# A change to a kernel

A Trainium2 kernel in raw Bass. Each change is traced through the code before it is run; then its result is given, and at the end why.

## The inputs

From the reference program:

~~~python
kernel_name = 'mk_cond_seq_d4_seqx_r2_ca15e9'
~~~

The reference program's inputs, by name, type and shape:

~~~text
x: float32 [2, 2048, 512]
itok_B_34_63: int32 [2]
fside_Bx16xSxS_0: float32 [2, 16, 2048, 2048]
itok_B_0_7: int32 [2]
condB_safetyscore: float32 [2]
itok_B_0_15: int32 [2]
mask_Bx1xSxS_bk0: bool [2, 1, 2048, 2048]
L0_cond_W_ada: float32 [512, 1024]
L0_cond_b_ada: float32 [1024]
L0_cond_Wq: float32 [512, 512]
L0_cond_bq: float32 [512]
L0_cond_Wk: float32 [512, 512]
L0_cond_bk: float32 [512]
L0_cond_Wv: float32 [512, 512]
L0_cond_bv: float32 [512]
L0_cond_Wo: float32 [512, 512]
L0_cond_bo: float32 [512]
L0_cond_W1: float32 [512, 2048]
L0_cond_b1: float32 [2048]
L0_cond_W2: float32 [2048, 512]
L0_cond_b2: float32 [512]
L0_cond_g2: float32 [512]
L0_cond_beta2: float32 [512]
L1_cond_Wi: float32 [8, 512, 2048]
L1_cond_bi: float32 [8, 2048]
L1_cond_Wo: float32 [8, 2048, 512]
L1_cond_bo: float32 [8, 512]
L1_cond_gamma: float32 [8, 512]
L1_cond_beta: float32 [8, 512]
L2_cond_U: float32 [512, 32]
L2_cond_V: float32 [512, 32]
L2_cond_safety_bias: float32 [512]
L2_cond_gate_w1: float32 [128, 512]
L2_cond_gate_b1: float32 [128]
L2_cond_gate_w2: float32 [1, 128]
L2_cond_gate_b2: float32 [1]
L2_cond_resp_w: float32 [512, 32]
L2_cond_resp_b: float32 [512]
L3_cond_down_W: float32 [128, 512]
L3_cond_down_b: float32 [128]
L3_cond_up_W: float32 [512, 128]
L3_cond_up_b: float32 [512]
L3_cond_expert_W: float32 [16, 128, 128]
L3_cond_expert_b: float32 [16, 128]
L3_cond_domain_emb: float32 [16, 128]
L3_cond_ln_gamma: float32 [512]
L3_cond_ln_beta: float32 [512]
~~~

## The kernel

This version passes the check below. Parts that the changes do not touch are left out, as marked.

~~~python
from contextlib import ExitStack
import numpy as np
import concourse.bass as bass
from concourse import mybir
ALU = mybir.AluOpType
ACT = mybir.ActivationFunctionType
F32 = mybir.dt.float32
F32R = mybir.dt.float32r
BF16 = mybir.dt.bfloat16
U8 = mybir.dt.uint8
I32 = mybir.dt.int32
RADD = bass.bass_isa.ReduceOp.add
P = 128
CH = 512
TPC = CH // P
# ... lines 16 to 20 left out
    def __init__(self, sem, early=0, unit=1):
        self.sem, self.early, self.unit = sem, early, unit
        self.head_start = early * unit
    def at(self, k):
        return (k + 1 + self.early) * self.unit
def sweep(eng, count, emit, head=0, tail=0, extra=0):
# ... lines 27 to 51 left out
def exists(n, count):
    return not isinstance(n, int) or 0 <= n < count
# ... lines 54 to 56 left out
    def sb(self, name, shape, dtype=F32):
        return self.ctx.enter_context(self.nc.sbuf_tensor(name, shape, dtype))
    def ps(self, name, shape, dtype=F32):
        return self.ctx.enter_context(self.nc.psum_tensor(name, shape, dtype))
    def sem(self, name):
        self.sems.append(self.nc.alloc_semaphore(name=name))
        return self.sems[-1]
    def count(self, name, early=0, unit=1):
        return Count(self.sem(name), early, unit)
# ... lines 66 to 78 left out
    return None if index is None else eng.value_load(index[0], min_val=0, max_val=index[1] - 1)
def layer_stats(dve, st, mv, x):
    for t in range(TPC):
        dve.bn_stats(st[:, t, :], x[:, t, :])
    dve.drain()
    for t in range(TPC):
        dve.bn_aggr(mv[:, t, :], st[:, t, :])
    dve.drain()
def project(nc, d, s, ident, batches, seq, dim, heads):
    KT = dim // P
    HD = dim // heads
    NCB = seq // CH
# ... lines 91 to 99 left out
    with Kit(nc) as k:
# ... lines 101 to 104 left out
        shift = k.sb("shift", [P, batches, dim])
# ... lines 106 to 126 left out
        st = k.sb("st", [P, TPC, 6])
        mv = k.sb("mv", [P, TPC, 2])
        sd = k.sb("sd", [P, TPC])
        rstd = k.sb("rstd", [P, TPC])
        xT = [k.sb(f"xT{j}", [P, 2, KT, CH], F32R) for j in range(2)]
# ... lines 132 to 141 left out
        w_hi, w_lo = k.count("p_w_hi"), k.count("p_w_lo")
        x_in = [k.count(f"p_x_in{j}", unit=16) for j in range(2)]
# ... lines 144 to 147 left out
        var_ready, sd_ready = k.count("p_var_ready"), k.count("p_sd_ready")
# ... lines 149 to 155 left out
        raw = [xin[:, 1].rearrange("p t n -> p (t n)"), xm[:, 1].rearrange("p t n -> p (t n)"), full[:].rearrange("p j n -> p (j n)")]
        flat = [[h[:].rearrange("p c n -> p (c n)") for h in pair] for pair in w]
        with nc.Block() as block:
# ... lines 159 to 211 left out
            def _(pe):
                def turn(n, i):
                    if i == 0:
                        pe.wait_ge(xm_ready.sem, xm_ready.at(n))
                    if n * TPC + i >= 2:
                        pe.wait_ge(lo_ready.sem, lo_ready.at(n * TPC + i - 2))
                    for c in range(KT):
                        last = pe.transpose(turned[:, i % 2, c, :], xm[:, n % 2, i, c * P:(c + 1) * P], ident[:])
                    last.then_inc(tile_turned.sem, 1)
# ... lines 221 to 259 left out
            def _(act):
                def root(n):
                    act.wait_ge(var_ready.sem, var_ready.at(n))
                    act.activation(sd[:], rstd[:], ACT.Sqrt).then_inc(sd_ready.sem, 1)
# ... lines 264 to 304 left out
            def _(dve):
                def stats(n):
                    dve.wait_ge(x_in[n % 2].sem, x_in[n % 2].at(n // 2))
                    layer_stats(dve, st, mv, xin[:, n % 2])
                    dve.tensor_scalar(rstd[:], mv[:, :, 1], 1e-5, None, ALU.add).then_inc(var_ready.sem, 1)
                def normalise(n):
                    dve.wait_ge(sd_ready.sem, sd_ready.at(n))
                    dve.reciprocal(rstd[:], sd[:])
                    dve.drain()
                    if n >= 2:
                        dve.wait_ge(xb_ready.sem, xb_ready.at(n - 2))
                    for i in range(TPC):
                        dve.tensor_scalar(xm[:, n % 2, i, :], xin[:, n % 2, i, :], mv[:, i, 0:1], rstd[:, i:i + 1], ALU.subtract, ALU.mult)
                def scale(n):
                    dve.drain()
                    for i in range(TPC):
                        dve.tensor_tensor(xm[:, n % 2, i, :], xm[:, n % 2, i, :], scale1[:, n // NCB, :], ALU.mult)
                def move(n):
                    dve.drain()
                    for i in range(TPC):
                        last = dve.tensor_tensor(xm[:, n % 2, i, :], xm[:, n % 2, i, :], shift[:, n // NCB, :], ALU.add)
                    last.then_inc(xm_ready.sem, 1)
# ... lines 327 to 415 left out
def attend(nc, d, s, ident, wo, sums, batches, seq, dim, heads):
    KT = dim // P
    NT = seq // P
    HD = dim // heads
    HG = P // HD
# ... lines 421 to 423 left out
    n_heads = n_it * HG
    GH = NT * HG
    MM = 512
    CT = 4
# ... lines 428 to 440 left out
    UNITS = (2, 4, 4, 4)
    first_unit = [sum(UNITS[:c]) for c in range(LOADS)]
    assert LOADS == HG and groups % 2 == 0
    with Kit(nc) as k:
# ... lines 445 to 449 left out
        probsT = k.sb("probsT", [P, sum(UNITS), CT, P])
# ... lines 451 to 454 left out
        ps_t = k.ps("ps_t", [P, 3, 512])
# ... lines 456 to 464 left out
        qk_done, scored, exp_done = k.count("qk_done"), k.count("scored"), k.count("exp_done")
        turned_act, turned_dve = k.count("turned_act"), k.count("turned_dve")
        moved_act, moved_dve = k.count("moved_act"), k.count("moved_dve")
        pv_done = k.sem("pv_done")
        ctx_ready = k.count("ctx_ready")
        ctx_out = [k.count(f"ctx_out{j}", unit=16) for j in range(2)]
        def pv_at(p):
# ... lines 472 to 477 stand in the diff
            @block.sync
            def _(sp):
# ... lines 480 to 538 left out
            def _(pe):
                def qk(n, s, gp, new_group, pair, body):
# ... lines 541 to 545 left out
                    if new_group and j == 0:
                        pe.wait_ge(k_in[gp][h].sem, k_in[gp][h].at(pair))
# ... lines 548 to 555 left out
                    last.then_inc(qk_done.sem, 1)
                def turn(n, slot, c, bank):
                    for i in range(CT):
# ... lines 559 to 577 stand in the diff
                        return
                    if 0 in parts and exists(p - PV_LAG - HG, n_heads):
                        pe.wait_ge(ctx_ready.sem, ctx_ready.at(p - PV_LAG - HG))
                    if isinstance(p, int) and p >= n_heads + 2:
                        pe.wait_ge(moved_dve.sem, moved_dve.at(2 * n_heads - 1))
                    if new_group and s == PV_LAG and 0 in parts:
                        pe.wait_ge(v_in[gp].sem, v_in[gp].at(pair))
                    for i in range(CT):
                        for c in parts:
                            m = s - PV_LAG - c
                            h = m % HG
                            buf = 1 - gp if new_group and m < 0 else gp
                            kt = c * CT + i
                            last = pe.matmul(ps_pv[h * HD:(h + 1) * HD, 0:P], values[:, buf, kt, h * HD:(h + 1) * HD],
# ... lines 592 to 597 stand in the diff
                        turn_most(p - 2, (s - 2) % SLOTS)
                    pv(p, s, gp, new_group, pair)
                    if exists(p - 2, n_heads):
                        turn_last(p - 2, (s - 2) % SLOTS)
                def group(pair, gp):
                    bodies = GH // BODY
                    base = (pair * 2 + gp) * bodies
# ... lines 605 to 618 left out
            def _(dve):
                def score(n):
# ... lines 621 to 626 left out
                    if n >= HG:
                        dve.wait_ge(exp_done.sem, exp_done.at(n - HG))
                    dve.tensor_tensor_reduce(out=part, in0=ps_s[:], in1=part, scale=-1.0, scalar=-LOW, op0=ALU.add, op1=ALU.min,
                                             accum_out=neg_top[:, n % HG:n % HG + 1]).then_inc(scored.sem, 1)
                def move(n, c, bank):
                    dve.wait_ge(turned_dve.sem, turned_dve.at(2 * n + c - 2))
                    if n >= UNITS[c]:
                        dve.wait_ge(pv_done, pv_at(n - UNITS[c] + PV_LAG + c))
                    dve.tensor_copy(probsT[:, unit(n, c)], ps_t[:, bank].rearrange("p (i m) -> p i m", m=P)).then_inc(moved_dve.sem, 1)
                dve.tensor_copy(ident16[:], ident[:]).then_inc(ident16_ready, 1)
                dve.wait_ge(wo_hi, 1)
                dve.tensor_tensor(wo[1][:], probsT[:, 0:KT].rearrange("p c i m -> p c (i m)"), wo[0][:].bitcast(F32), ALU.subtract)\
                   .then_inc(wo_lo, 1)
                score(0)
# ... lines 641 to 647 stand in the diff
            def _(act):
                def exp(n):
                    part = scores[:, n % SLOTS]
                    act.wait_ge(scored.sem, scored.at(n))
# ... lines 652 to 661 stand in the diff
                    act.wait_ge(pv_done, pv_at(n + PV_LAG + LOADS - 1))
                    if h == 0 and it >= 2:
                        act.wait_ge(ctx_out[it % 2].sem, ctx_out[it % 2].at(it // 2 - 1))
                    act.activation(ctxT[rows, it % 2], ps_pv[rows, 0:P], ACT.Copy).then_inc(ctx_ready.sem, 1)
                act.wait_ge(wo_in, 16)
                act.activation(wo[0][:], probsT[:, 0:KT].rearrange("p c i m -> p c (i m)"), ACT.Copy).then_inc(wo_hi, 1)
                for n in range(n_heads + PV_LAG + LOADS - 1):
                    if 0 <= n - 6 < n_heads:
                        context(n - 6)
                    if n < n_heads:
                        exp(n)
                    if n == 1:
                        act.wait_ge(wo_lo, 1)
# ... lines 675 to 681 stand in the diff
    HG = P // HD
    NG = heads // HG
    n_tiles = batches * NT
# ... lines 685 to 705 stand in the diff
        ctx_in = [k.count(f"ctx_in{j}", unit=16) for j in range(CTX)]
        x0_in = [k.count(f"x0_in{j}", unit=16) for j in range(ROWS)]
        x1_out = [k.count(f"x1_out{j}", unit=16) for j in range(ROWS)]
        inv_ready = k.sem("inv_ready")
# ... lines 710 to 716 stand in the diff
                return w1[side][:, 2 * h:2 * h + 2, q * QF * P:(q + 1) * QF * P]
            return w2[side][:, q * QF + 2 * h:q * QF + 2 * h + 2, :]
        def raw_view(piece):
            q, i, h = piece // 4, piece // 2 % 2, piece % 2
            if i == 0:
# ... lines 722 to 728 stand in the diff
                def load_ctx(u):
                    if u >= CTX:
                        sp.wait_ge(normal_ready.sem, normal_ready.at(u - CTX))
                    sp.dma_start(ctx[:, u % CTX], ctx_v[u]).then_inc(ctx_in[u % CTX].sem, 16)
                def load_rows(u):
                    if u >= ROWS:
                        sp.wait_ge(x1_out[u % ROWS].sem, x1_out[u % ROWS].at(u // ROWS - 1))
                    sp.dma_start(x[:, u % ROWS], x0_v[u]).then_inc(x0_in[u % ROWS].sem, 16)
                def store(u):
# ... lines 738 to 752 stand in the diff
                    if u >= 2:
# ... lines 754 to 759 stand in the diff
            def _(pe):
                def spread_inv(u):
                    pe.wait_ge(wide_ready.sem, wide_ready.at(u))
                    if u >= SPREAD:
                        pe.wait_ge(normal_ready.sem, normal_ready.at(u - SPREAD))
                    for g in range(NG):
                        last = pe.transpose(spread[:, u % SPREAD, g, :], wide[:, u % 2, g, :], ident[:])
# ... lines 767 to 769 left out
                for u in range(n_tiles):
                    pe.wait_ge(lo_ready.sem, lo_ready.at(u))
                    if u >= OUT:
                        pe.wait_ge(x1_ready.sem, x1_ready.at(u - OUT))
# ... lines 774 to 780 left out
            def _(act):
                def widen(u):
# ... lines 783 to 785 left out
                    act.activation(wide[:, u % 2].rearrange("p g (h e) -> p g h e", e=HD),
                                   inv_v[:, b, :, t, :].unsqueeze(3).broadcast_to([P, NG, HG, HD]), ACT.Copy).then_inc(wide_ready.sem, 1)
                def high(u):
# ... lines 789 to 791 left out
                    act.activation(cT[u % 2][0][:], normal[:, u % 2], ACT.Copy).then_inc(hi_ready.sem, 1)
# ... lines 793 to 796 left out
                for u in range(n_tiles):
                    if u + 1 < n_tiles:
# ... lines 799 to 807 stand in the diff
                    dve.wait_ge(ctx_in[u % CTX].sem, ctx_in[u % CTX].at(u // CTX))
                    dve.wait_ge(spread_done.sem, spread_done.at(u))
                    if u >= 2:
                        dve.wait_ge(hi_ready.sem, hi_ready.at(u - 2))
                    dve.drain()
                    dve.tensor_tensor(normal[:, u % 2], spread[:, u % SPREAD], ctx[:, u % CTX], ALU.mult).then_inc(normal_ready.sem, 1)
# ... lines 814 to 817 left out
                dve.reciprocal(sums[:], sums[:]).then_inc(inv_ready, 1)
                normalise(0)
                normalise(1)
                low(0)
                for u in range(n_tiles):
                    if u + 2 < n_tiles:
# ... lines 824 to 837 stand in the diff
    NQ = FT // QF
    NCB = seq // CH
    n_first = batches * NCB
    n_all = 2 * n_first
    starts = [0] + [n_first + b * NCB for b in range(batches)]
# ... lines 843 to 851 left out
    def phase(n):
        return sum(n >= v for v in starts) - 1
    def weight(name, ph, e):
        return d[names[name][0]] if ph == 0 else d[names[name][1]][e]
    def first(n):
        return n < n_first
    def src(n):
        return x1_v[n] if first(n) else x2_v[n - n_first]
# ... lines 860 to 871 stand in the diff
        sd = k.sb("sd_ffn", [P, TPC])
        act_out = k.sb("act_out", [P, 2, CH])
        a = [[k.sb(f"a{j}{h}", [P, CH], F32R) for h in ("hi", "lo")] for j in range(A_BUFS)]
        turned = k.ps("turned_ffn", [P, 2, KT, P])
        up = k.ps("up", [P, 2, CH])
# ... lines 877 to 887 stand in the diff
        biased, taken = k.count("n_biased"), k.count("n_taken")
        normal, y_ready, y_added = k.count("n_normal"), k.count("n_y_ready"), k.count("n_y_added")
        y_last = k.sem("n_y_last")
        gs_sq, gs_root, gs_inv = k.count("n_gs_sq"), k.count("n_gs_root"), k.count("n_gs_inv")
        def pieces(n, f):
            for v, ph in zip(starts[1:], range(1, len(starts))):
                g = (n - (v - 1)) * FT + f
# ... lines 895 to 900 left out
        def part_of(q, i, side):
            if i == 0:
                return w1[side][:, :, q * QF * P:(q + 1) * QF * P]
            return w2[side][:, q * QF:(q + 1) * QF, :]
        def raw_view(ph, q, i, e):
            if i == 0:
                return weight("w1", ph, e)[:, q * QF * P:(q + 1) * QF * P].rearrange("(c p) n -> p c n", p=P)
            return weight("w2", ph, e)[q * QF * P:(q + 1) * QF * P, :].rearrange("(c p) n -> p c n", p=P)
        with nc.Block() as block:
            @block.sync
            def _(sp):
                e = [None] + [read_index(sp, (experts[b], E)) for b in range(batches)]
                def rows(ph):
                    for row, name in ((gain, "gain"), (beta, "beta")):
                        sp.dma_start(row[:], weight(name, ph, e[ph]).partition_broadcast(P)).then_inc(rows_in, 16)
                def bias_row(ph):
                    sp.dma_start(b2[:], weight("b2", ph, e[ph]).partition_broadcast(P)).then_inc(b2_in, 16)
                def bias_col(ph):
                    sp.dma_start(b1[:, ph % 2, :], weight("b1", ph, e[ph]).rearrange("(c p) -> p c", p=P)).then_inc(b1_in, 16)
# ... lines 920 to 929 stand in the diff
                for n in range(n_all):
                    if n in starts[1:]:
                        ph = phase(n)
                        sp.wait_ge(biased.sem, biased.at(n - 1))
                        bias_row(ph)
                        if ph + 1 < len(starts):
                            sp.wait_ge(act_ready.sem, act_ready.at(n * FT - 1))
                            bias_col(ph + 1)
                        if ph == 1:
                            sp.wait_ge(h_ready.sem, h_ready.at(n_first - 1))
                            rows(ph)
                    if first(n):
                        sp.wait_ge(taken.sem, taken.at((n + 1) * TPC - 1))
                    elif n < n_all - 1:
# ... lines 944 to 950 stand in the diff
                        sp.wait_ge(y_out.sem, y_out.at(n))
                        if not first(n):
                            sp.wait_ge(y_added.sem, y_added.at(n - n_first))
                        load(n + 2)
                sp.wait_ge(y_out.sem, y_out.at(n_all - 1))
            @block.gpsimd
            def _(pool):
# ... lines 958 to 967 stand in the diff
                        pool.drain().then_inc(y_ready.sem, 1)
                    else:
                        pool.wait_ge(y_last, 1)
                    if m % NCB == 0:
                        pool.tensor_tensor(total[:], y[:, 0], y[:, 1], ALU.add)
                    else:
                        pool.tensor_tensor(total[:], total[:], y[:, 0], ALU.add)
                        pool.drain()
                        pool.tensor_tensor(total[:], total[:], y[:, 1], ALU.add)
                    for t in range(2, TPC):
                        pool.drain()
                        last = pool.tensor_tensor(total[:], total[:], y[:, t], ALU.add)
                    last.then_inc(y_added.sem, 1)
                    pool.wait_ge(y_added.sem, y_added.at(m))
# ... lines 982 to 992 stand in the diff
                        last = pe.transpose(turned[:, t % 2, c, :], rows[:, t, c * P:(c + 1) * P], ident[:])
                    last.then_inc(tile_turned.sem, 1)
                def rise(n, f):
                    i = n * FT + f
                    if n in starts[1:] and f % QF == 0:
                        pe.wait_ge(w_lo.sem, w_lo.at((phase(n) - 1) * 2 * NQ + 2 * (f // QF)))
# ... lines 999 to 1035 left out
            def _(act):
                e = [None] + [read_index(act, (experts[b], E)) for b in range(batches)]
                def root(i):
                    act.wait_ge(var_ready.sem, var_ready.at(i))
                    act.activation(sd[:], var[:], ACT.Sqrt).then_inc(sd_ready.sem, 1)
                def turned_hi(n):
# ... lines 1042 to 1049 stand in the diff
                    for f in range(FT):
                        i = n * FT + f
# ... lines 1052 to 1059 stand in the diff
                            if what == "load":
                                if piece >= 1:
                                    act.wait_ge(w_lo.sem, w_lo.at(piece - 1))
                                act.dma_start(hn[:].rearrange("p t c -> p (t c)").rearrange("p (c n) -> p c n", c=KT),
                                              raw_view(to, q, j, e[to])).then_inc(raw_in.sem, 16)
                            else:
                                act.wait_ge(raw_in.sem, raw_in.at(piece))
                                if j == 1:
                                    act.wait_ge(down_done.sem, down_done.at((starts[to] - 1) * (FT - 1) + min(4 * q + 3, FT - 2)))
                                    if q == NQ - 1:
                                        act.wait_ge(tile_done.sem, tile_done.at(starts[to] * TPC - 1))
                                act.activation(part_of(q, j, 0), hn[:].rearrange("p t c -> p (t c)").rearrange("p (c n) -> p c n", c=KT),
                                               ACT.Copy).then_inc(w_hi.sem, 1)
                        if first(n) and f % spacing == 0:
                            act.wait_ge(gs_sq.sem, gs_sq.at(n * steps + f // spacing))
                            act.activation(ortho["root"][:], ortho["sq"][:], ACT.Sqrt).then_inc(gs_root.sem, 1)
# ... lines 1076 to 1083 left out
            def _(dve):
                def stats(v):
                    layer_stats(dve, st, mv, v)
                def variance(eps):
                    dve.tensor_scalar(var[:], mv[:, :, 1], eps, None, ALU.add).then_inc(var_ready.sem, 1)
                def normalise(i, v, to):
                    dve.wait_ge(sd_ready.sem, sd_ready.at(i))
                    dve.reciprocal(var[:], sd[:])
                    dve.drain()
                    for t in range(TPC):
                        last = dve.tensor_scalar(to[:, t, :], v[:, t, :], mv[:, t, 0:1], var[:, t:t + 1], ALU.subtract, ALU.mult)
                    return last
                def scale(v):
                    return dve.tensor_tensor(v, v, gain[:].unsqueeze(1).broadcast_to([P, TPC, dim]), ALU.mult)
                def shift(v):
                    return dve.tensor_tensor(v, v, beta[:].unsqueeze(1).broadcast_to([P, TPC, dim]), ALU.add)
                def turned_lo(n):
                    for t in range(TPC):
                        dve.wait_ge(hi_ready.sem, hi_ready.at(n * TPC + t))
                        dve.tensor_tensor(xT[1][:, :, t * P:(t + 1) * P], turned[:, t % 2],
# ... lines 1104 to 1118 stand in the diff
                    new = n + 1 < n_first
                    for f in range(FT):
                        i = n * FT + f
                        hi, lo = a[i % A_BUFS]
                        dve.wait_ge(act_ready.sem, act_ready.at(i))
                        if i >= A_BUFS:
                            v = i - A_BUFS
                            if v % FT == FT - 1:
                                dve.wait_ge(tile_done.sem, tile_done.at((v // FT + 1) * TPC - 1))
# ... lines 1128 to 1131 left out
                        dve.tensor_tensor(lo[:], act_out[:, f % 2], hi[:].bitcast(F32), ALU.subtract).then_inc(split.sem, 1)
                        for what, to, q, j, piece in pieces(n, f):
                            if what == "split":
                                dve.wait_ge(w_hi.sem, w_hi.at(piece))
                                dve.tensor_tensor(part_of(q, j, 1), hn[:].rearrange("p t c -> p (t c)").rearrange("p (c n) -> p c n", c=KT),
                                                  part_of(q, j, 0).bitcast(F32), ALU.subtract).then_inc(w_lo.sem, 1)
                        if first(n) and f % spacing == 1:
                            dve.wait_ge(gs_root.sem, gs_root.at(n * steps + f // spacing))
                            dve.tensor_scalar(ortho["inv"][:], ortho["root"][:], 1e-8, None, ALU.add)
                            dve.drain()
# ... lines 1142 to 1151 stand in the diff
                        if new and f == 11:
# ... lines 1153 to 1179 stand in the diff
                shift(y).then_inc(y_last, 1)
def gram_schmidt(nc, pool, k, o, sq_ready, inv_ready):
    X, R, KT = o["X"], o["R"], o["KT"]
# ... lines 1183 to 1185 left out
    sums = k.sb("gs_sums", [P, 2, R])
    dots = k.sb("gs_dots", [P, 2, R])
    coef = k.sb("gs_coef", [P, 2, R])
    scale = k.sb("gs_scale", [P, 2, R])
    loaded = k.sem("gs_loaded")
    done = k.sem("gs_done")
    for m in range(2):
        for c in range(KT):
            pool.dma_start(o["raw"][:, m, c, :], o["src"][m][c * P:(c + 1) * P, :]).then_inc(loaded, 16)
    pool.dma_start(later[:], o["later_src"].rearrange("i j -> (i j)").partition_broadcast(P)).then_inc(loaded, 16)
    pool.wait_ge(loaded, 16 * (2 * KT + 1))
    pool.tensor_copy(X[:], o["raw"][:].rearrange("p m c j -> p m j c")).then_inc(done, 1)
# ... lines 1198 to 1230 left out
def finish(nc, d, s, ident, totals, ortho, experts, out, batches, seq, dim):
    KT = dim // P
    R = ortho["R"]
    X = ortho["X"]
    NCB = seq // CH
# ... lines 1236 to 1241 left out
    with Kit(nc) as k:
        x = k.sb("x_f", [P, n_chunks, TPC, dim])
        xT = k.sb("xT_f", [P, KT, CH])
        feats = k.sb("feats", [P, P])
        hid = k.sb("hid", [P, CH])
        st = k.sb("st_f", [P, TPC, 6])
        mv = k.sb("mv_f", [P, 2, TPC, 2])
        var = k.sb("var_f", [P, 2, TPC])
        sd = k.sb("sd_f", [P, 2, TPC])
# ... lines 1251 to 1261 left out
        gain = k.sb("gain3", [P, dim])
        beta = k.sb("beta3", [P, dim])
# ... lines 1264 to 1297 left out
        small_in, rows_in = k.sem("f_small_in"), k.sem("f_rows_in")
        mats_in, experts_in = k.sem("f_mats_in"), k.sem("f_experts_in")
        x_in = [k.sem(f"f_x_in{n}") for n in range(n_chunks)]
# ... lines 1301 to 1315 left out
        var_ready, sd_ready = k.count("f_var_ready"), k.count("f_sd_ready")
        scaled, half_done, passed = k.count("f_scaled"), k.count("f_half_done"), k.sem("f_passed")
        y_ready, y_out = k.count("f_y_ready"), k.sem("f_y_out")
# ... lines 1319 to 1333 left out
        rows = [
# ... lines 1335 to 1340 left out
        with nc.Block() as block:
# ... lines 1342 to 1373 left out
            def _(pe):
                def turn(n, t):
                    if t == 0:
                        pe.wait_ge(x_in[n], 16)
                    if n * TPC + t >= 2:
                        pe.wait_ge(tile_moved.sem, tile_moved.at(n * TPC + t - 2))
                    for c in range(KT):
                        last = pe.transpose(ps[:, t % 2, c * P:(c + 1) * P], x[:, n, t, c * P:(c + 1) * P], ident[:])
                    last.then_inc(tile_turned.sem, 1)
# ... lines 1383 to 1485 left out
            def _(act):
# ... lines 1487 to 1491 left out
                def root(n):
                    act.wait_ge(var_ready.sem, var_ready.at(n))
                    act.activation(sd[:, n % 2], var[:, n % 2], ACT.Sqrt).then_inc(sd_ready.sem, 1)
# ... lines 1495 to 1524 left out
            def _(dve):
# ... lines 1526 to 1543 left out
                def normalise(n):
                    dve.wait_ge(sd_ready.sem, sd_ready.at(n))
                    dve.reciprocal(var[:, n % 2], sd[:, n % 2])
                    dve.drain()
                    if n < n_chunks - 1:
                        for t in range(TPC):
                            last = dve.tensor_scalar(x[:, n, t, :], x[:, n, t, :], mv[:, n % 2, t, 0:1], var[:, n % 2, t:t + 1],
                                                     ALU.subtract, ALU.mult)
                        last.then_inc(scaled.sem, 1)
                        return
                    for t in range(TPC):
                        dve.scalar_tensor_tensor(out=x[:, n, t, :], in0=x[:, n, t, :], scalar=mv[:, n % 2, t, 0:1], in1=gain[:],
                                                 op0=ALU.subtract, op1=ALU.mult)
                    dve.drain()
                    for t in range(TPC):
                        last = dve.scalar_tensor_tensor(out=x[:, n, t, :], in0=x[:, n, t, :], scalar=var[:, n % 2, t:t + 1], in1=beta[:],
                                                        op0=ALU.mult, op1=ALU.add)
                    dve.wait_ge(y_ready.sem, y_ready.at(n - 1))
                    dve.drain().then_inc(y_ready.sem, 1)
# ... lines 1563 to 1624 left out
def program(nc, d, out):
    batches, seq, dim = d["x"].shape
    heads = d["fside_Bx16xSxS_0"].shape[1]
    dff = d["L0_cond_W1"].shape[1]
    R = d["L2_cond_U"].shape[1]
    rows = batches * seq
# ... lines 1631 to 1644 left out
    with Kit(nc) as k:
        ident = k.sb("ident", [P, P])
        index = k.sb("index", [1, 2, batches], I32)
        start = k.sem("start")
        with nc.Block() as block:
            @block.sync
            def _(sp):
                sp.dma_start(ident[:], d["ident"]).then_inc(start, 16)
                sp.dma_start(index[:, 0, :], d["itok_B_0_7"].rearrange("(o b) -> o b", o=1)).then_inc(start, 16)
                sp.dma_start(index[:, 1, :], d["itok_B_0_15"].rearrange("(o b) -> o b", o=1)).then_inc(start, 16)
                sp.wait_ge(start, 48)
        project(nc, d, s, ident, batches, seq, dim, heads)
        pair = [k.sb(f"pair_{h}", [P, KT, CH], F32R) for h in ("hi", "lo")]
        sums = k.sb("sums", [P, rows // P * heads])
        attend(nc, d, s, ident, pair, sums, batches, seq, dim, heads)
        ortho = {"X": k.sb("gs_X", [P, 2, R, KT]), "raw": k.sb("gs_raw", [P, 2, KT, R]), "R": R, "KT": KT,
                 "src": (d["L2_cond_U"], d["L2_cond_V"]), "later_src": d["later"], "root": k.sb("gs_root_t", [P, 2]),
                 "sq": k.sb("gs_sq_t", [P, 2]), "inv": k.sb("gs_inv_t", [P, 2]), "passed": k.sem("gs_passed")}
        totals = [k.sb(f"total{b}", [P, dim]) for b in range(batches)]
# ... lines 1664 to 1671 stand in the diff
    from concourse.bass_utils import run_bass_kernel_spmd as _run
    nc = _bacc.Bacc("TRN2", target_bir_lowering=False, num_devices=1)
    arrays = {name: np.ascontiguousarray(a) for name, a in inputs.items()}
    dim = arrays["x"].shape[-1]
    R = arrays["L2_cond_U"].shape[1]
# ... lines 1677 to 1689 left out
~~~

## The check

Each version is built for the chip and then run in the instruction-level simulator with its race detector on. The run must end, and the outputs must be finite and agree with the reference within bounds. A version can fail by a data race, a semaphore race, a deadlock, NaN or inf, wrong values, a read of memory that it has not written, or a refusal by the build. The simulator fills memory that was never written with NaN and refuses most reads of bytes that still belong to an earlier tile.

## Change 1, to the kernel above

~~~diff
--- before.py
+++ after.py
@@ -472,6 +472,8 @@
             return p - PV_LAG + 1
         def masked_at(n):
             return masked.at(n - n // SLOTS - 1)
+        def near(n):
+            return n % 2
         def unit(n, c):
             return first_unit[c] + n % UNITS[c]
         with nc.Block() as block:
@@ -559,19 +561,19 @@
                         kt = c * CT + i
                         last = pe.transpose(ps_t[:, bank, i * P:(i + 1) * P], scores[:, slot, kt * P:(kt + 1) * P], ident[:])
                     last.then_inc((turned_act if c < 2 else turned_dve).sem, 1)
+                def turn_ready(n):
+                    pe.wait_ge(exp_done.sem, exp_done.at(n))
+                    if exists(n - 1, n_heads):
+                        pe.wait_ge(moved_act.sem, moved_act.at(2 * (n - 1) + 1))
                 def turn_most(n, slot):
-                    before = exists(n - 1, n_heads)
-                    pe.wait_ge(exp_done.sem, exp_done.at(n))
-                    if before:
+                    turn(n, slot, 0, near(slot))
+                    if exists(n - 1, n_heads):
                         pe.wait_ge(moved_dve.sem, moved_dve.at(2 * (n - 1) + 1))
-                    turn(n, slot, 0, 0)
-                    if before:
-                        pe.wait_ge(moved_act.sem, moved_act.at(2 * (n - 1) + 1))
-                    turn(n, slot, 1, 1)
+                    turn(n, slot, 1, 1 - near(slot))
                     turn(n, slot, 2, 2)
                 def turn_last(n, slot):
                     pe.wait_ge(moved_act.sem, moved_act.at(2 * n))
-                    turn(n, slot, 3, 0)
+                    turn(n, slot, 3, near(slot))
                 def pv(p, s, gp, new_group, pair):
                     parts = [c for c in range(LOADS) if exists(p - PV_LAG - c, n_heads)]
                     if not parts:
@@ -592,6 +594,8 @@
                                              probsT[:, unit(m, c), i, :], start=(kt == 0), stop=(kt == NT - 1), skip_group_check=True)
                     last.then_inc(pv_done, 1)
                 def step(p, s, gp, new_group, pair, body):
+                    if exists(p - 2, n_heads):
+                        turn_ready(p - 2)
                     if exists(p, n_heads):
                         qk(p, s, gp, new_group, pair, body)
                     if exists(p - 2, n_heads):
@@ -641,7 +645,7 @@
                 for n in range(n_heads + 2):
                     if n >= 2:
                         move(n - 2, 2, 2)
-                        move(n - 2, 3, 0)
+                        move(n - 2, 3, near(n))
                     if n + 1 < n_heads:
                         score(n + 1)
             @block.scalar
@@ -652,10 +656,11 @@
                     act.activation(part, part, ACT.Exp, bias=neg_top[:, n % HG:n % HG + 1], scale=-1.0, accum_out=sums[:, n:n + 1])\
                        .then_inc(exp_done.sem, 1)
                 def move(n, c):
+                    bank = near(n) if c == 0 else 1 - near(n)
                     if n >= UNITS[c]:
                         act.wait_ge(pv_done, pv_at(n - UNITS[c] + PV_LAG + c))
                     act.wait_ge(turned_act.sem, turned_act.at(2 * n + c))
-                    act.activation(probsT[:, unit(n, c)], ps_t[:, c].rearrange("p (i m) -> p i m", m=P), ACT.Copy).then_inc(moved_act.sem, 1)
+                    act.activation(probsT[:, unit(n, c)], ps_t[:, bank].rearrange("p (i m) -> p i m", m=P), ACT.Copy).then_inc(moved_act.sem, 1)
                 def context(n):
                     it, h = n // HG, n % HG
                     rows = slice(h * HD, (h + 1) * HD)
@@ -675,7 +680,7 @@
                     if 0 <= n - 1 < n_heads:
                         move(n - 1, 0)
                         move(n - 1, 1)
-def out_proj(nc, d, s, ident, wo, sums, w1, w2, batches, seq, dim, heads, dff):
+def out_proj(nc, d, s, ident, wo, sums, w1, w2, ahead, batches, seq, dim, heads, dff):
     KT = dim // P
     NT = seq // P
     HD = dim // heads
@@ -685,21 +690,28 @@
     FT = dff // P
     QF = 4
     NQ = FT // QF
-    CTX, ROWS, SPREAD, OUT = 6, 8, 4, 4
-    LEAD = 5
+    CTX, ROWS, SPREAD, OUT = 3, 6, 4, 4
+    LEAD = 3
     HALVES = 2
     ctx_v = s["ctx"].rearrange("u p (g m) -> u p g m", m=P)
     x0_v = s["x0"].rearrange("(u p) c -> u p c", p=P)
     x1_v = s["x1"].rearrange("(u p) c -> u p c", p=P)
+    first_v = s["x1"].rearrange("(n t p) c -> n p t c", p=P, t=TPC)[0]
+    hn, gain, beta = ahead["hn"], ahead["gain"], ahead["beta"]
     n_pieces = 2 * NQ * HALVES
-    every = n_tiles // n_pieces
+    tile_of = [j * 3 // 2 for j in range(n_pieces)]
+    LN_AT = tile_of[-1] + 2
+    assert LN_AT + 3 + TPC <= n_tiles
     with Kit(nc) as k:
         ctx = k.sb("ctx_in", [P, CTX, KT, P])
         x = k.sb("x_o", [P, ROWS, dim])
         wide = k.sb("wide_o", [P, 2, KT, P])
         normal = k.sb("normal_o", [P, 2, KT, P])
         cT = [[k.sb(f"cT{j}{h}", [P, KT, P], F32R) for h in ("hi", "lo")] for j in range(2)]
-        raw = k.sb("raw_o", [P, 1024])
+        st = k.sb("st_o", [P, TPC, 6])
+        mv = k.sb("mv_o", [P, TPC, 2])
+        var = k.sb("var_o", [P, TPC])
+        sd = k.sb("sd_o", [P, TPC])
         inv_v = sums[:].rearrange("p (b g t h) -> p b g t h", b=batches, g=NG, h=HG)
         spread = k.ps("spread_o", [P, SPREAD, KT, P])
         out = k.ps("out_o", [P, OUT, dim])
@@ -710,7 +722,10 @@
         wide_ready, spread_done = k.count("wide_ready"), k.count("spread_done")
         normal_ready, hi_ready, lo_ready = k.count("normal_ready"), k.count("hi_ready_o"), k.count("lo_ready_o")
         out_done, x1_ready = k.count("out_done"), k.count("x1_ready")
-        raw_in, w_hi, w_lo = k.count("raw_in_o", unit=16), k.count("w_hi_o"), k.count("w_lo_o")
+        first_in, rows_in = k.sem("first_in"), k.sem("rows_in_o")
+        var_ready, sd_ready = k.sem("var_ready_o"), k.sem("sd_ready_o")
+        raw_in = [k.count(f"raw_in_o{j}", unit=16) for j in range(2)]
+        w_hi, w_lo = k.count("w_hi_o"), k.count("w_lo_o")
         def part_of(piece, side):
             q, i, h = piece // 4, piece // 2 % 2, piece % 2
             if i == 0:
@@ -722,7 +737,8 @@
                 return d["L0_cond_W1"][2 * h * P:(2 * h + 2) * P, q * QF * P:(q + 1) * QF * P].rearrange("(c p) n -> p c n", p=P)
             low = (q * QF + 2 * h) * P
             return d["L0_cond_W2"][low:low + 2 * P, :].rearrange("(c p) n -> p c n", p=P)
-        raw_pcn = raw[:].rearrange("p (c n) -> p c n", c=2)
+        def raw(piece):
+            return hn[:, 2 * (piece % 2):2 * (piece % 2) + 2, :]
         with nc.Block() as block:
             @block.sync
             def _(sp):
@@ -738,15 +754,27 @@
                     sp.wait_ge(x1_ready.sem, x1_ready.at(u))
                     sp.dma_start(x1_v[u], x[:, u % ROWS]).then_inc(x1_out[u % ROWS].sem, 16)
                 def load_weights(piece):
-                    if piece >= 1:
-                        sp.wait_ge(w_lo.sem, w_lo.at(piece - 1))
-                    sp.dma_start(raw_pcn, raw_view(piece)).then_inc(raw_in.sem, 16)
+                    if piece >= 2:
+                        sp.wait_ge(w_lo.sem, w_lo.at(piece - 2))
+                    sp.dma_start(raw(piece), raw_view(piece)).then_inc(raw_in[piece % 2].sem, 16)
                 for u in range(LEAD):
                     load_ctx(u)
                     load_rows(u)
+                def load_first():
+                    for u in range(TPC):
+                        sp.wait_ge(x1_out[u].sem, x1_out[u].at(0))
+                    sp.dma_start(ahead["x"][:], first_v).then_inc(first_in, 16)
+                    sp.dma_start(gain[:], d["L0_cond_g2"].partition_broadcast(P)).then_inc(rows_in, 16)
+                    sp.dma_start(beta[:], d["L0_cond_beta2"].partition_broadcast(P)).then_inc(rows_in, 16)
+                    sp.dma_start(ahead["b1"][:, 0, :], d["L0_cond_b1"].rearrange("(c p) -> p c", p=P)).then_inc(rows_in, 16)
+                load_weights(0)
+                load_weights(1)
                 for u in range(n_tiles):
-                    if u % every == 0:
-                        load_weights(u // every)
+                    for piece in range(2, n_pieces):
+                        if tile_of[piece] - 1 == u:
+                            load_weights(piece)
+                    if u == 2 * TPC + 2:
+                        load_first()
                     if u + LEAD < n_tiles:
                         load_ctx(u + LEAD)
                         load_rows(u + LEAD)
@@ -754,6 +782,7 @@
                         store(u - 2)
                 store(n_tiles - 2)
                 store(n_tiles - 1)
+                sp.wait_ge(rows_in, 48)
                 for j in range(ROWS):
                     sp.wait_ge(x1_out[j].sem, x1_out[j].at((n_tiles - 1 - j) // ROWS))
             @block.tensor
@@ -799,9 +828,13 @@
                         high(u + 1)
                     if u + 3 < n_tiles:
                         widen(u + 3)
-                    if u % every == 0:
-                        act.wait_ge(raw_in.sem, raw_in.at(u // every))
-                        act.activation(part_of(u // every, 0), raw_pcn, ACT.Copy).then_inc(w_hi.sem, 1)
+                    for piece in range(n_pieces):
+                        if tile_of[piece] == u:
+                            act.wait_ge(raw_in[piece % 2].sem, raw_in[piece % 2].at(piece // 2))
+                            act.activation(part_of(piece, 0), raw(piece), ACT.Copy).then_inc(w_hi.sem, 1)
+                    if u == LN_AT:
+                        act.wait_ge(var_ready, 1)
+                        act.activation(sd[:], var[:], ACT.Sqrt).then_inc(sd_ready, 1)
             @block.vector
             def _(dve):
                 def normalise(u):
@@ -824,14 +857,31 @@
                         normalise(u + 2)
                     if u + 1 < n_tiles:
                         low(u + 1)
-                    if u % every == 1:
-                        dve.wait_ge(w_hi.sem, w_hi.at(u // every))
-                        dve.tensor_tensor(part_of(u // every, 1), raw_pcn, part_of(u // every, 0).bitcast(F32), ALU.subtract)\
-                           .then_inc(w_lo.sem, 1)
+                    for piece in range(n_pieces):
+                        if tile_of[piece] + 1 == u:
+                            dve.wait_ge(w_hi.sem, w_hi.at(piece))
+                            dve.tensor_tensor(part_of(piece, 1), raw(piece), part_of(piece, 0).bitcast(F32), ALU.subtract)\
+                               .then_inc(w_lo.sem, 1)
                     dve.wait_ge(x0_in[u % ROWS].sem, x0_in[u % ROWS].at(u // ROWS))
                     dve.wait_ge(out_done.sem, out_done.at(u))
                     dve.tensor_tensor(x[:, u % ROWS], out[:, u % OUT, :], x[:, u % ROWS], ALU.add).then_inc(x1_ready.sem, 1)
-def ffn(nc, d, s, ident, w1, w2, xT, totals, ortho, experts, batches, seq, dim, dff):
+                    if u == LN_AT:
+                        dve.wait_ge(first_in, 16)
+                        layer_stats(dve, st, mv, ahead["x"])
+                        dve.tensor_scalar(var[:], mv[:, :, 1], 1e-5, None, ALU.add).then_inc(var_ready, 1)
+                    if u == LN_AT + 2:
+                        dve.wait_ge(sd_ready, 1)
+                        dve.reciprocal(var[:], sd[:])
+                        dve.wait_ge(rows_in, 48)
+                    for t in range(TPC):
+                        if u == LN_AT + 3 + t:
+                            dve.drain()
+                            dve.scalar_tensor_tensor(out=hn[:, t], in0=ahead["x"][:, t], scalar=mv[:, t, 0:1], in1=gain[:],
+                                                     op0=ALU.subtract, op1=ALU.mult)
+                            dve.drain()
+                            dve.scalar_tensor_tensor(out=hn[:, t], in0=hn[:, t], scalar=var[:, t:t + 1], in1=beta[:],
+                                                     op0=ALU.mult, op1=ALU.add)
+def ffn(nc, d, s, ident, w1, w2, xT, ahead, totals, ortho, experts, batches, seq, dim, dff):
     KT = dim // P
     FT = dff // P
     QF = 4
@@ -860,12 +910,9 @@
     def dst(n):
         return x2_v[n] if first(n) else x3_v[n - n_first]
     with Kit(nc) as k:
-        b1 = k.sb("b1", [P, 2, FT])
+        b1, gain, beta, hn = ahead["b1"], ahead["gain"], ahead["beta"], ahead["hn"]
         b2 = k.sb("b2", [P, dim])
-        gain = k.sb("gain", [P, dim])
-        beta = k.sb("beta", [P, dim])
-        x = k.sb("x_ffn", [P, 2, TPC, dim])
-        hn = k.sb("hn", [P, TPC, dim])
+        x = [ahead["x"], k.sb("x_ffn", [P, TPC, dim])]
         st = k.sb("st_ffn", [P, TPC, 6])
         mv = k.sb("mv_ffn", [P, TPC, 2])
         var = k.sb("var_ffn", [P, TPC])
@@ -877,11 +924,11 @@
         out = k.ps("out_ffn", [P, TPC, dim])
         b1_in = k.sem("n_b1_in")
         rows_in, b2_in = k.sem("n_rows_in"), k.sem("n_b2_in")
-        x_in = [k.count(f"n_x_in{j}", unit=16) for j in range(2)]
+        x_in = [k.count("n_x_in0", early=-1, unit=16), k.count("n_x_in1", unit=16)]
         y_out = k.count("n_y_out", unit=16)
         raw_in = k.count("n_raw_in", unit=16)
         w_hi, w_lo = k.count("n_w_hi"), k.count("n_w_lo")
-        var_ready, sd_ready, h_ready = k.count("n_var_ready"), k.count("n_sd_ready"), k.count("n_h_ready")
+        var_ready, sd_ready, h_ready = k.count("n_var_ready", early=-1), k.count("n_sd_ready", early=-1), k.count("n_h_ready", early=-1)
         tile_turned, hi_ready, lo_ready = k.count("n_tile_turned"), k.count("n_hi_ready"), k.count("n_lo_ready")
         up_done, act_ready, split = k.count("n_up_done"), k.count("n_act_ready"), k.count("n_split")
         down_done, tile_done = k.count("n_down_done"), k.count("n_tile_done")
@@ -920,10 +967,7 @@
                 def load(n):
                     if n >= n_first:
                         sp.wait_ge(y_out.sem, y_out.at(n - n_first))
-                    sp.dma_start(x[:, n % 2], src(n)).then_inc(x_in[n % 2].sem, 16)
-                load(0)
-                rows(0)
-                bias_col(0)
+                    sp.dma_start(x[n % 2][:], src(n)).then_inc(x_in[n % 2].sem, 16)
                 load(1)
                 bias_row(0)
                 bias_col(1)
@@ -944,7 +988,7 @@
                         sp.wait_ge(y_ready.sem, y_ready.at(n - n_first))
                     else:
                         sp.wait_ge(y_last, 1)
-                    sp.dma_start(dst(n), x[:, n % 2]).then_inc(y_out.sem, 16)
+                    sp.dma_start(dst(n), x[n % 2][:]).then_inc(y_out.sem, 16)
                     if n + 1 in starts[2:]:
                         rows(phase(n + 1))
                     if n + 2 < n_all:
@@ -958,10 +1002,10 @@
                 gram_schmidt(nc, pool, k, ortho, gs_sq, gs_inv)
                 for n in range(n_first, n_all):
                     m = n - n_first
-                    b, y, total = m // NCB, x[:, n % 2], totals[m // NCB]
+                    b, y, total = m // NCB, x[n % 2][:], totals[m // NCB]
                     pool.wait_ge(normal.sem, normal.at(m))
                     if n < n_all - 1:
-                        pool.wait_ge(rows_in, 32 * (phase(n) + 1))
+                        pool.wait_ge(rows_in, 32 * phase(n))
                         pool.tensor_tensor(y, y, gain[:].unsqueeze(1).broadcast_to([P, TPC, dim]), ALU.mult)
                         pool.drain()
                         pool.tensor_tensor(y, y, beta[:].unsqueeze(1).broadcast_to([P, TPC, dim]), ALU.add)
@@ -982,11 +1026,11 @@
             @block.tensor
             def _(pe):
                 def turn(n, t):
-                    if t == 0 and first(n):
+                    if t == 0 and first(n) and n > 0:
                         pe.wait_ge(h_ready.sem, h_ready.at(n))
                     if t == 0 and not first(n):
                         pe.wait_ge(x_in[n % 2].sem, x_in[n % 2].at(n // 2))
-                    rows = hn[:] if first(n) else x[:, n % 2]
+                    rows = hn[:] if first(n) else x[n % 2][:]
                     if n * TPC + t >= 2:
                         pe.wait_ge(lo_ready.sem, lo_ready.at(n * TPC + t - 2))
                     for c in range(KT):
@@ -1042,8 +1086,6 @@
                     for t in range(TPC):
                         act.wait_ge(tile_turned.sem, tile_turned.at(n * TPC + t))
                         act.activation(xT[0][:, :, t * P:(t + 1) * P], turned[:, t % 2], ACT.Copy).then_inc(hi_ready.sem, 1)
-                act.wait_ge(b1_in, 32)
-                root(0)
                 turned_hi(0)
                 for n in range(n_all):
                     ph = phase(n)
@@ -1052,8 +1094,8 @@
                         act.wait_ge(up_done.sem, up_done.at(i))
                         if i >= 2:
                             act.wait_ge(split.sem, split.at(i - 2))
-                        if n in starts[2:] and f == 0:
-                            act.wait_ge(b1_in, 16 * (ph + 1))
+                        if n in starts[1:] and f == 0:
+                            act.wait_ge(b1_in, 16 * ph)
                         act.activation(act_out[:, f % 2], up[:, f % 2], ACT.Gelu_apprx_sigmoid if ph == 0 else ACT.Gelu,
                                        bias=b1[:, ph % 2, f:f + 1]).then_inc(act_ready.sem, 1)
                         for what, to, q, j, piece in pieces(n, f):
@@ -1104,15 +1146,6 @@
                                           xT[0][:, :, t * P:(t + 1) * P].bitcast(F32), ALU.subtract).then_inc(lo_ready.sem, 1)
                 def done_at(i):
                     return down_done.at(i // FT * (FT - 1) + i % FT)
-                dve.wait_ge(x_in[0].sem, x_in[0].at(0))
-                stats(x[:, 0])
-                variance(1e-5)
-                normalise(0, x[:, 0], hn)
-                dve.wait_ge(rows_in, 32)
-                dve.drain()
-                scale(hn[:])
-                dve.drain()
-                shift(hn[:]).then_inc(h_ready.sem, 1)
                 turned_lo(0)
                 for n in range(n_all):
                     old = n - 1 >= n_first
@@ -1142,10 +1175,10 @@
                             dve.reciprocal(ortho["inv"][:], ortho["inv"][:]).then_inc(gs_inv.sem, 1)
                         if new and f == 6:
                             dve.wait_ge(x_in[(n + 1) % 2].sem, x_in[(n + 1) % 2].at((n + 1) // 2))
-                            stats(x[:, (n + 1) % 2])
+                            stats(x[(n + 1) % 2][:])
                             variance(1e-5)
                         if new and f == 8:
-                            normalise(n + 1, x[:, (n + 1) % 2], hn)
+                            normalise(n + 1, x[(n + 1) % 2][:], hn)
                         if new and f == 9:
                             dve.drain()
                             scale(hn[:])
@@ -1153,27 +1186,28 @@
                             dve.drain()
                             shift(hn[:]).then_inc(h_ready.sem, 1)
                         if old and f == 1:
-                            stats(x[:, (n - 1) % 2])
+                            stats(x[(n - 1) % 2][:])
                             variance(1e-12)
                         if old and f == 3:
-                            normalise(n - 1, x[:, (n - 1) % 2], x[:, (n - 1) % 2]).then_inc(normal.sem, 1)
+                            normalise(n - 1, x[(n - 1) % 2][:], x[(n - 1) % 2][:]).then_inc(normal.sem, 1)
                         if f == 13:
                             dve.wait_ge(b2_in, 16 * (phase(n) + 1))
-                            dve.wait_ge(x_in[n % 2].sem, x_in[n % 2].at(n // 2))
+                            if n > 0:
+                                dve.wait_ge(x_in[n % 2].sem, x_in[n % 2].at(n // 2))
                             dve.wait_ge(tile_turned.sem, tile_turned.at((n + 1) * TPC - 1))
-                            dve.tensor_tensor(x[:, n % 2], x[:, n % 2], b2[:].unsqueeze(1).broadcast_to([P, TPC, dim]), ALU.add)\
+                            dve.tensor_tensor(x[n % 2][:], x[n % 2][:], b2[:].unsqueeze(1).broadcast_to([P, TPC, dim]), ALU.add)\
                                .then_inc(biased.sem, 1)
                     if n + 1 < n_all:
                         turned_lo(n + 1)
                     for t in range(TPC):
                         dve.wait_ge(tile_done.sem, tile_done.at(n * TPC + t))
-                        dve.tensor_tensor(x[:, n % 2, t, :], out[:, t, :], x[:, n % 2, t, :], ALU.add).then_inc(taken.sem, 1)
+                        dve.tensor_tensor(x[n % 2][:, t, :], out[:, t, :], x[n % 2][:, t, :], ALU.add).then_inc(taken.sem, 1)
                     dve.drain()
-                y = x[:, (n_all - 1) % 2]
+                y = x[(n_all - 1) % 2][:]
                 stats(y)
                 variance(1e-12)
                 normalise(n_all - 1, y, y).then_inc(normal.sem, 1)
-                dve.wait_ge(rows_in, 32 * len(starts))
+                dve.wait_ge(rows_in, 32 * (len(starts) - 1))
                 dve.drain()
                 scale(y)
                 dve.drain()
@@ -1664,8 +1698,10 @@
         with Kit(nc) as m:
             w1 = [m.sb(f"w1_{h}", [P, KT, dff], F32R) for h in ("hi", "lo")]
             w2 = [m.sb(f"w2_{h}", [P, dff // P, dim], F32R) for h in ("hi", "lo")]
-            out_proj(nc, d, s, ident, pair, sums, w1, w2, batches, seq, dim, heads, dff)
-            ffn(nc, d, s, ident, w1, w2, pair, totals, ortho, [(index[0:1, 0, b:b + 1]) for b in range(batches)], batches, seq, dim, dff)
+            ahead = {"x": m.sb("x_first", [P, TPC, dim]), "hn": m.sb("hn", [P, TPC, dim]), "gain": m.sb("gain", [P, dim]),
+                     "beta": m.sb("beta", [P, dim]), "b1": m.sb("b1", [P, 2, dff // P])}
+            out_proj(nc, d, s, ident, pair, sums, w1, w2, ahead, batches, seq, dim, heads, dff)
+            ffn(nc, d, s, ident, w1, w2, pair, ahead, totals, ortho, [(index[0:1, 0, b:b + 1]) for b in range(batches)], batches, seq, dim, dff)
         finish(nc, d, s, ident, totals, ortho, [index[0:1, 1, b:b + 1] for b in range(batches)], out, batches, seq, dim)
 def kernel(**inputs):
     import concourse.bacc as _bacc
~~~

### Trace

1. The hunks, in order.
- `attend`: adds `near`; `ps_t` chunks 0, 1, 3 swap banks 0 and 1 by head parity; `turn_ready` moves the `exp_done` and `moved_act` waits ahead of `qk`.
- `out_proj`: CTX 6 to 3, ROWS 8 to 6, LEAD 5 to 3; `raw_o` becomes halves of `hn` with two `raw_in` semaphores; `tile_of` replaces `every`; `load_first` fills `ahead["x"]`, gain, beta and `b1[:, 0]`; DVE and ACT normalise chunk 0 into `hn`.
- `ffn`: buffers come from `ahead`; `x_in[0]`, `var_ready`, `sd_ready`, `h_ready` get `early=-1`; `load(0)`, `rows(0)`, `bias_col(0)`, `root(0)` and the first normalisation go, with ACT's `wait_ge(b1_in, 32)`; `b1_in` and `rows_in` targets are lowered.
- `program`: allocates `ahead` outside both phases.

2. Banks in `attend`. Head 4 uses banks 0, 1, 2, 0; head 5 uses 1, 0, 2, 1. Head 5 chunk 0 enters bank 1, last held by head 4 chunk 1; `turn_ready` waits `moved_act.at(9)`. Chunk 1 enters bank 0, last held by head 4 chunk 3; `moved_dve.at(9)` covers it and chunk 2. Chunk 3 waits `moved_act.at(2 * n)`. ACT computes `near(n)`; DVE uses `near(n)` for head n-2, same parity. PE uses the slot's parity, which needs SLOTS even. Its definition is left out. GH is 64 and a slot index from s must repeat over bodies dividing the group, which points to an even SLOTS.

3. Can the earlier waits deadlock? PE at step p wants `exp_done(p-2)` before `qk(p)`. `qk(p-2)` is issued, `score(p-2)` follows moves of head p-5, and `exp(p-2)` follows `context(p-8)`. The ACT loop bound against `context(n - 6)` gives PV_LAG 3, so that context needs the PV of step p-2, already issued. `moved_act` of head p-3 needs turns from step p-1 and PV no later than p-2. No visible cycle.

4. Rings in `out_proj`. With 32 tiles, `load_ctx(u+3)` waits `normal_ready.at(u)`, produced in DVE trip u-2. `load_rows(u+3)` waits for the store of tile u-3, issued in SP trip u-1. At u=3, row slot 0 waits for tile 0, stored in trip 2. Final waits: j=0 gives 31//6=5 (tile 30), j=1 gives 5 (tile 31), j=2 gives 4 (tile 26). All match.

5. Weight pieces. With 16 pieces, `tile_of` is 0, 1, 3, 4, ... 22. Piece 2 loads in SP trip 2, after `w_lo.at(0)` from DVE trip 1. Piece 15 loads at trip 21, after piece 13 split in trip 20. Piece k and k+2 share a semaphore, but k+2 is issued only after the split of k, which follows ACT's wait. Shapes are [P, 2, 512] on both sides. No mixed counts here.

6. Chunk 0 ahead. `load_first` runs at u=10; `load_rows(6..9)` at u=3..6 already waited out the first stores of slots 0..3. So tile 6's later store on `x1_out[0]` cannot stand in for tile 0's. DVE takes stats at u=24, ACT waits `var_ready` after its `high(25)` and `widen(27)`, so DVE trip 24 has those inputs. The unseen PE spread lines cannot be checked fully. DVE writes `hn` at u=27..30, after piece 15's split at 23, with drains before each dependent read. `rows_in` 48 is the total of its three DMAs.

7. Space near the limit, per partition in bytes, taking batches 2, dim 512, dff 2048: ident 512, index 16, pair 16384, sums 2048, totals 4096, weights 131072: 154128. `ahead` 8192+8192+2048+2048+128 = 20608. Phase buffers 6144+12288+4096+4096+8192+160 = 34976. Sum 209712, plus 64R for the two R-sized tensors. Against about 208 KiB usable (the Trainium skill, SBUF page), R=32 gives 211760, leaving about 1,100 less small padding. R is 32, from `L2_cond_U: float32 [512, 32]` and the printed `R = d["L2_cond_U"].shape[1]`. R=64 would already overfill the passing `ffn`, whose `later` row, broadcast as R*R values, would be 16384 there. No refusal follows.

8. Shifted counts in `ffn`. `at(k)` is now k*unit. `x_in[0].at(1)` for chunk 2 is 16, the first load. Variances run n=1..7 then 8 onward, so `var_ready.at(8)`=8 matches the eighth increment. `h_ready.at(7)`=7 matches seven shifts. Chunk 0 transposes use `hn` from the earlier block, whose end separates the phases. `rows_in` is 32 for phase 1 and 64 for phase 2; `rows(2)` is issued after the wait on `y_ready`, which follows the pool's 32 wait, so it is ordered.

9. `b1_in` now. SP issues `bias_col(1)` before its loop with no wait, the first +16. At n=8, `ph + 1 < len(starts)` holds, and SP waits `biased.at(7)` and `act_ready.at(127)`, then issues `bias_col(2)`, the second +16. ACT waits `b1_in` at n=8, f=0 for `16 * ph` = 16, and at n=12 for 32. Does anything prove `bias_col(1)` finished before `bias_col(2)` starts? Formerly ACT's `wait_ge(b1_in, 32)` preceded every activation, so `act_ready.at(127)` implied it. That wait is removed, and phase 0 ACT trips use `b1[:, 0]` with no `b1_in` wait.

10. Other paths tested: `biased` depends on `b2_in`, `x_in` and `tile_turned`; SP's `taken` and `y_out` waits concern x. None observes `b1_in`. The SP prologue is printed in full and has no wait. Both DMAs are issued by SP, but the Trainium skill's DMA page says completion is not FIFO per issuing engine, and that two DMAs in flight sharing one semaphore can satisfy a wait with a mixture of engine increments. `bias_col(2)` is issued after the last phase 0 activation and is unordered with ACT's next wait. The value 16 can therefore be met by the second DMA's increments, while `b1[:, 1]` is read.

11. `b1[:, 0]` overwritten by `bias_col(2)` is itself safe: `act_ready.at(127)` proves phase 0 reads are done. The final wait 32 is a total and is sound.

12. Ranking. The only fault found is the partial wait on `b1_in` at n=8, with two DMAs that nothing orders. In simulated time `bias_col(1)` lands long before, so values would likely be right, but the ordering is absent on every schedule and the race detector should name the semaphore. The tight space and the unseen PE lines remain lesser risks. The forecast is a semaphore race.

Verdict before the run: it fails with a semaphore race (chance of passing: 20 in 100).

### Result

The version passed the check. It also gave the right result on a Trainium2 chip.

## Why change 1 passed

A near version failed with a semaphore race:

~~~text
SemaphoreRace: Activation (I-21012) waits for semaphore $129 raw_in_o >= 16, which can be met by SP (I-20142) (incremented it to 16) and also by SP (I-20143) (incremented it to 32): on hardware the wait may pass after either.
~~~

From that version to this one:

~~~diff
--- before.py
+++ after.py
@@ -725,5 +725,6 @@
         first_in, rows_in = k.sem("first_in"), k.sem("rows_in_o")
         var_ready, sd_ready = k.sem("var_ready_o"), k.sem("sd_ready_o")
-        raw_in, w_hi, w_lo = k.count("raw_in_o", unit=16), k.count("w_hi_o"), k.count("w_lo_o")
+        raw_in = [k.count(f"raw_in_o{j}", unit=16) for j in range(2)]
+        w_hi, w_lo = k.count("w_hi_o"), k.count("w_lo_o")
         def part_of(piece, side):
             q, i, h = piece // 4, piece // 2 % 2, piece % 2
@@ -756,5 +757,5 @@
                     if piece >= 2:
                         sp.wait_ge(w_lo.sem, w_lo.at(piece - 2))
-                    sp.dma_start(raw(piece), raw_view(piece)).then_inc(raw_in.sem, 16)
+                    sp.dma_start(raw(piece), raw_view(piece)).then_inc(raw_in[piece % 2].sem, 16)
                 for u in range(LEAD):
                     load_ctx(u)
@@ -830,5 +831,5 @@
                     for piece in range(n_pieces):
                         if tile_of[piece] == u:
-                            act.wait_ge(raw_in.sem, raw_in.at(piece))
+                            act.wait_ge(raw_in[piece % 2].sem, raw_in[piece % 2].at(piece // 2))
                             act.activation(part_of(piece, 0), raw(piece), ACT.Copy).then_inc(w_hi.sem, 1)
                     if u == LN_AT:
~~~

The easiest place to break is the weight prefetch. SP calls `load_weights(0)` and `load_weights(1)` with nothing between them, since `if piece >= 2:` skips both. The near version counted both on one `raw_in`. ACT's wait for piece 0, `raw_in.at(0)` = 16, then ran with both DMAs possibly in flight. The message names this: `raw_in_o >= 16` can be met by I-20142 or I-20143. The rule comes from the message, and the DMA page agrees: two DMAs in flight must not share a semaphore on which a wait counts only the first, because partial engine increments can add up to 16.

The passing version uses `raw_in[piece % 2]` and `.at(piece // 2)`. The two pieces now count apart. Piece 2 reuses the first semaphore only after `w_lo.at(0)`, which follows ACT's wait for piece 0.

`b1_in` shares one semaphore too, but `bias_col(1)` and `bias_col(2)` do not overlap. Between them SP passes `sp.wait_ge(y_out.sem, y_out.at(n))`, first at n = 0. The DMA page makes each engine's semaphore increment a strongly ordered write, landing after all earlier writes of that engine. Both the bias load and the store have 128 partitions outermost, hence k = 16. The full `y_out` increment therefore implies that `bias_col(1)` has landed. That the checker reasons this way is likely; no message shows it.

The trace in hindsight. Step 10 went wrong: "SP's `taken` and `y_out` waits concern x. None observes `b1_in`." It took "completion is not FIFO per issuing engine" as ruling out every inference. The page's example is a later DMA with k = 1 after one with k = 16. Here `b1[:, ph % 2, :]` and the store of `x[n % 2][:]` both use all 16 engines, and the strongly ordered increment carries the order on each. The printed `sp.wait_ge(y_out.sem, y_out.at(n))` stands before `bias_col(2)` is issued. Step 12's "absent on every schedule" falls with it.

Steps 9 and 10 were right that ACT's removed `wait_ge(b1_in, 32)` had given an order, but it was not the only one. Step 5 correctly closed the near version's risk: reuse of each `raw_in` semaphore follows the split. Step 7's arithmetic adds up, and its dim, dff and R are those of the printed input shapes.

To carry over. When a change prefetches through a shared semaphore or drops a wait, check whether the two DMAs can be in flight together, counting a full wait on a later DMA that the same engine issued on the same queue and that uses all the same SDMA engines. DMAs issued back to back, with a wait for the first alone, need a semaphore each.
